# Attention value windows: two-plane hi/lo layout, double-buffered by eight blocks instead of by sixteen-block chunk

A Trainium2 kernel in raw Bass, reviewed for correctness before it was run.

## The reference

~~~python
import numpy as np
import jax
import jax.numpy as jnp
def _softmax(x, axis=-1):
    return jax.nn.softmax(x, axis=axis)
def _gelu(x):
    return jax.nn.gelu(x, approximate=True)
def _silu(x):
    return jax.nn.silu(x)
def _sigmoid(x):
    return jax.nn.sigmoid(x)
def _layernorm(x, axis=-1, eps=1e-05):
    m = jnp.mean(x, axis=axis, keepdims=True)
    v = jnp.var(x, axis=axis, keepdims=True)
    return (x - m) / jnp.sqrt(v + eps)
def _scatter_add(tgt, idx, src, axis=0):
    return tgt.at[idx].add(src)
def _segment_sum(src, seg, n):
    return jax.ops.segment_sum(src, seg, n)
kernel_name = 'mk_seq_postln_d1_jaxref_r8_fb465f'
def setup_inputs(seed: int=0):
    np.random.seed(seed)
    _w = jnp.asarray
    def _L0_attn_setup():
        import jax, jax.numpy as jnp
        import numpy as np
        HEADS = 16
        DIM_HEAD = 64
        HEIGHT = 16
        KERNEL = 5
        DILATION = 1
        ALPHA = 32 ** 2
        def stable_softmax(t, axis=-1, alpha=ALPHA):
            t = t / alpha
            t = t - jax.lax.stop_gradient(jnp.max(t, axis=axis, keepdims=True))
            return jax.nn.softmax(t * alpha, axis=axis)
        key = jax.random.key(seed)
        ks = jax.random.split(key, 5)
        b, n, dim = (4, 4097, 128)
        inner = HEADS * DIM_HEAD
        x = jax.random.normal(ks[0], (b, n, dim), dtype=jnp.float32)
        w_qkv = jax.random.normal(ks[1], (dim, 3 * inner), dtype=jnp.float32) * dim ** (-0.5)
        w_out = jax.random.normal(ks[2], (inner, dim), dtype=jnp.float32) * inner ** (-0.5)
        b_out = jax.random.normal(ks[3], (dim,), dtype=jnp.float32) * 0.02
        w_th = jax.random.normal(ks[4], (HEADS, HEADS), dtype=jnp.float32) * HEADS ** (-0.5)
        return {'x': x, 'w_qkv': w_qkv, 'w_out': w_out, 'b_out': b_out, 'w_th': w_th}
    _L0_attn_in = _L0_attn_setup()
    def _L0_ffn_setup():
        import jax, jax.numpy as jnp
        import numpy as np
        EPS = 1e-08
        def _ternary_linear(x, w):
            alpha = jnp.mean(jnp.abs(w))
            w_t = jnp.sign(w) * (jnp.abs(w) > 0.5 * alpha).astype(w.dtype)
            w_q = w + jax.lax.stop_gradient(w_t - w)
            d = x.shape[-1]
            rms = jnp.sqrt(jnp.sum(x * x, axis=-1, keepdims=True)) / jnp.sqrt(jnp.asarray(d, x.dtype))
            x_norm = x / (rms + EPS)
            return jnp.einsum('bsd,fd->bsf', x_norm, w_q)
        key = jax.random.key(seed)
        k1, k2, k3 = jax.random.split(key, 3)
        d_model, d_ff = (128, 512)
        B, S = (4, 512)
        x = jax.random.normal(k1, (B, S, d_model), dtype=jnp.float32)
        w_up = jax.random.normal(k2, (d_ff, d_model), dtype=jnp.float32) * 0.02
        w_down = jax.random.normal(k3, (d_model, d_ff), dtype=jnp.float32) * 0.02
        return {'x': x, 'w_up': w_up, 'w_down': w_down}
    _L0_ffn_in = _L0_ffn_setup()
    _d = {'L0_attn_x': _L0_attn_in['x'], 'L0_attn_w_qkv': _L0_attn_in['w_qkv'], 'L0_attn_w_out': _L0_attn_in['w_out'], 'L0_attn_b_out': _L0_attn_in['b_out'], 'L0_attn_w_th': _L0_attn_in['w_th'], 'L0_ffn_w_up': _L0_ffn_in['w_up'], 'L0_ffn_w_down': _L0_ffn_in['w_down']}
    _x0 = _d['L0_attn_x']
    _d['L0_attn_x'] = jax.random.normal(jax.random.fold_in(jax.random.key(seed), 1), (2, 1024, 128), dtype=_x0.dtype)
    del _x0
    return _d
def reference(L0_attn_x, L0_attn_w_qkv, L0_attn_w_out, L0_attn_b_out, L0_attn_w_th, L0_ffn_w_up, L0_ffn_w_down):
    def _L0_attn_ref(x, w_qkv, w_out, b_out, w_th):
        import jax, jax.numpy as jnp
        import numpy as np
        HEADS = 16
        DIM_HEAD = 64
        HEIGHT = 16
        KERNEL = 5
        DILATION = 1
        ALPHA = 32 ** 2
        def stable_softmax(t, axis=-1, alpha=ALPHA):
            t = t / alpha
            t = t - jax.lax.stop_gradient(jnp.max(t, axis=axis, keepdims=True))
            return jax.nn.softmax(t * alpha, axis=axis)
        b, n, dim = x.shape
        h, d = (HEADS, DIM_HEAD)
        height, K, dil = (HEIGHT, KERNEL, DILATION)
        pad = dil * (K - 1) // 2
        scale = d ** (-0.5)
        kernel_numel = K * height
        seq_pad = -(n - 1) % height
        xp = jnp.pad(x, ((0, 0), (0, seq_pad), (0, 0))) if seq_pad > 0 else x
        qkv = xp @ w_qkv
        q, k, v = jnp.split(qkv, 3, axis=-1)
        if n == 1:
            return v @ w_out + b_out
        out_bos = v[:, :1]
        def to_heads(t):
            return t.reshape(b, -1, h, d).transpose(0, 2, 1, 3)
        q, k, v = map(to_heads, (q, k, v))
        q = q * scale
        k_bos, k = (k[:, :, 0], k[:, :, 1:])
        v_bos, v = (v[:, :, 0], v[:, :, 1:])
        q = q[:, :, 1:]
        X = q.shape[2] // height
        k = k.reshape(b, h, X, height, d)
        v = v.reshape(b, h, X, height, d)
        kp = jnp.pad(k, ((0, 0), (0, 0), (pad, pad), (0, 0), (0, 0)))
        vp = jnp.pad(v, ((0, 0), (0, 0), (pad, pad), (0, 0), (0, 0)))
        idx = jnp.arange(X)[:, None] + jnp.arange(K)[None, :] * dil
        kw = kp[:, :, idx].reshape(b, h, X, kernel_numel, d)
        vw = vp[:, :, idx].reshape(b, h, X, kernel_numel, d)
        kb = jnp.broadcast_to(k_bos[:, :, None, None, :], (b, h, X, 1, d))
        vb = jnp.broadcast_to(v_bos[:, :, None, None, :], (b, h, X, 1, d))
        kw = jnp.concatenate([kb, kw], axis=3)
        vw = jnp.concatenate([vb, vw], axis=3)
        qw = q.reshape(b, h, X, height, d)
        sim = jnp.einsum('bhnid,bhnjd->bhnij', qw, kw)
        seq_len = X * height
        q_range = jnp.arange(seq_len).reshape(X, height)
        k_range = jnp.pad(jnp.arange(seq_len).reshape(X, height), ((pad, pad), (0, 0)), constant_values=seq_len)
        kr = k_range[idx].reshape(X, kernel_numel)
        mask = q_range[:, :, None] < kr[:, None, :]
        mask = jnp.pad(mask, ((0, 0), (0, 0), (1, 0)), constant_values=False)
        mask_value = -jnp.finfo(sim.dtype).max
        sim = jnp.where(mask[None, None], mask_value, sim)
        attn = stable_softmax(sim, axis=-1)
        attn = jnp.einsum('gh,bhnij->bgnij', w_th, attn)
        out = jnp.einsum('bhnij,bhnjd->bhnid', attn, vw)
        out = out.transpose(0, 2, 3, 1, 4).reshape(b, X * height, h * d)
        out = jnp.concatenate([out_bos, out], axis=1)
        return (out @ w_out + b_out)[:, :n]
    def _L0_ffn_ref(x, w_up, w_down):
        import jax, jax.numpy as jnp
        import numpy as np
        EPS = 1e-08
        def _ternary_linear(x, w):
            alpha = jnp.mean(jnp.abs(w))
            w_t = jnp.sign(w) * (jnp.abs(w) > 0.5 * alpha).astype(w.dtype)
            w_q = w + jax.lax.stop_gradient(w_t - w)
            d = x.shape[-1]
            rms = jnp.sqrt(jnp.sum(x * x, axis=-1, keepdims=True)) / jnp.sqrt(jnp.asarray(d, x.dtype))
            x_norm = x / (rms + EPS)
            return jnp.einsum('bsd,fd->bsf', x_norm, w_q)
        h = jax.nn.gelu(_ternary_linear(x, w_up), approximate=False)
        return _ternary_linear(h, w_down)
    x = L0_attn_x
    x = _layernorm(x + _L0_attn_ref(x, L0_attn_w_qkv, L0_attn_w_out, L0_attn_b_out, L0_attn_w_th), axis=-1)
    x = _layernorm(x + _L0_ffn_ref(x, L0_ffn_w_up, L0_ffn_w_down), axis=-1)
    return x
_drawn_inputs = setup_inputs
def setup_inputs(seed=0):
    import zlib
    import numpy as np
    out = dict(_drawn_inputs(seed))
    spreads = {}
    factors = {'L0_attn_b_out': 2.782}
    for name, (base, spread) in spreads.items():
        noise = np.random.default_rng([zlib.crc32(name.encode()), seed]).standard_normal(out[name].shape)
        drawn = base * np.exp(spread * noise) if base else spread * noise
        out[name] = jnp.asarray(drawn.astype(out[name].dtype))
    for name, factor in factors.items():
        out[name] = (out[name] * factor).astype(out[name].dtype)
    return out
~~~

## The kernel before

This version passed the check below.

Parts that the change does not touch are left out, as marked.

~~~python
import concourse.bass as bass
from concourse import mybir
from contextlib import ExitStack, nullcontext
F32 = mybir.dt.float32
F32R = mybir.dt.float32r
BF16 = mybir.dt.bfloat16
ALU = mybir.AluOpType
ACT = mybir.ActivationFunctionType
AX = mybir.AxisListType
RADD = bass.bass_isa.ReduceOp.add
B, N, D = 2, 1024, 128
H, DH = 16, 64
INNER = H * DH
FF = 512
P = 128
BLK = 16
SEG = BLK + 1
WIN = 3 * SEG - 1
PITCH = 64
IL = 8
ITER_TOK = 512
ITERS = B * N // ITER_TOK
IBLK = ITER_TOK // BLK
CHUNK = 256
CBLK = CHUNK // BLK
CPAIR = CBLK // 2
STEP_BLK = 4
SLOTS = IBLK // STEP_BLK
TILES = 2 * STEP_BLK
NEG = -float(2.0 ** 100)
XCOLS = (IBLK + 2) * SEG
LEAD = 2 * BLK
XROWS = LEAD + ITER_TOK
SCALE = float(DH) ** -0.5
EPS_LN, EPS_RMS = 1e-5, 1e-8
TPI = ITER_TOK // P
NT = B * N // P
FT = FF // P
CONSTS = (-0.5, 0.5, -1.0, EPS_LN, EPS_RMS, 1.0 / FF)
MINUS_HALF, HALF, MINUS_ONE, C_EPS_LN, C_EPS_RMS, C_PER_FF = range(6)
def attention_ffn(nc, x, w_qkv, w_out, b_out, w_th, w_up, w_down, out, x_rows, bos_rows, pt_rows):
    ctx = ExitStack()
    with ctx:
        def sb(name, shape, dt=F32):
            return ctx.enter_context(nc.sbuf_tensor(name, shape, dt))
        def sem(name):
            return ctx.enter_context(nc.semaphore(name))
        ident = sb("ident", [P, P])
        sel = sb("sel", [P, P], BF16)
        mask = sb("mask", [P, 2, TILES * WIN], BF16)
        sel8 = sb("sel8", [P, IL])
        wth8 = sb("wth8", [P, H])
        kron = sb("kron", [P, P])
        zrow = sb("zrow", [LEAD, 3 * P])
        tsum = sb("tsum", [P, 8])
        v0T = sb("v0T", [P, 8 * B])
        consts = sb("consts", [P, len(CONSTS), TPI])
        b_sb = sb("b_sb", [P, 1])
        Gh = sb("Gh", [P, H, P], F32R)
        Gl = sb("Gl", [P, H, P], F32R)
        Mh = sb("Mh", [P, H, P], F32R)
        Ml = sb("Ml", [P, H, P], F32R)
        bosT = sb("bosT", [P, B])
        wuT = sb("wuT", [P, FF], F32R)
        wdT = sb("wdT", [P, FT, P], F32R)
        xq = sb("xq", [P, NT, P])
        with ExitStack() as queries:
            xTh = queries.enter_context(nc.sbuf_tensor("xTh", [P, B * N], F32R))
        attnT = sb("attnT", [P, B * N])
        xTl = sb("xTl", [P, B * N], F32R)
        xT17 = sb("xT17", [P, ITERS, IBLK + 2, SEG])
        xw = [sb(f"xw{i}", [P, CPAIR, 3, P], F32R) for i in range(2)]
        with ExitStack() as prep:
            def pb(name, shape, dt=F32):
                return prep.enter_context(nc.sbuf_tensor(name, shape, dt))
            wT = pb("wT", [P, 24, P])
            PT = pb("PT", [P, H, P])
            wo_p = pb("wo_p", [P, 8, IL, H])
            w_sb = [pb(f"w_sb{i}", [P, INNER]) for i in range(3)]
            wo_sb = pb("wo_sb", [P, 8, P])
            R = pb("R", [P, H, P])
            w_ff = pb("w_ff", [P, 2, FF])
            tern = pb("tern", [P, 2, FF])
            xs = pb("xs", [P, NT, 2, P])
        with ExitStack() as attention:
            def ab(name, shape, dt=F32):
                return attention.enter_context(nc.sbuf_tensor(name, shape, dt))
            CTh, CTl = [], []
            for i in range(2):
                CTh.append(ab(f"CTh{i}", [P, H, CHUNK], F32R))
                CTl.append(ab(f"CTl{i}", [P, H, CHUNK], F32R))
            AT = [ab(f"AT{i}", [P, 2, 512], F32R) for i in range(2)]
            Yb = [ab(f"Yb{i}", [P, CHUNK // IL, P]) for i in range(2)]
            E = [ab(f"E{i}", [P, TILES, PITCH]) for i in range(2)]
            mx = [ab(f"mx{i}", [P, TILES]) for i in range(2)]
# ... lines 96 to 111 left out
        mv2 = sb("mv2", [P, TPI, 2])
        inv = sb("inv", [P, NT])
        hss = sb("hss", [P, TPI])
        hinv = sb("hinv", [P, TPI])
# ... lines 116 to 120 left out
        bank = [ctx.enter_context(nc.psum_tensor(f"bank{i}", [P, 512], F32)) for i in range(8)]
        S_BANK, Y_BANK, T_BANK, C_BANK, O_BANK = [0, 1], [2, 3], 4, [5, 6], 7
# ... lines 123 to 127 left out
        s_fill, s_eva, s_evd = map(sem, ("s_fill", "s_evac_act", "s_evac_dve"))
        s_wop, s_xsh, s_xsl, s_xrows, s_pt, s_R = map(sem, ("s_wop", "s_xsh", "s_xsl", "s_xrows", "s_pt", "s_R"))
        s_asum, s_atot, s_thr, s_ternd, s_tern = map(sem, ("s_asum", "s_atot", "s_thr", "s_ternd", "s_tern"))
        s_mask, s_sel = sem("s_mask"), sem("s_sel")
        MASKS = 1 + 2 * 4 + 2
        s_win = [sem("s_win0"), sem("s_win1")]
        s_Y, s_Ye = sem("s_Y"), sem("s_Ye")
        s_S, s_max, s_sub, s_exp, s_sum, s_rec, s_norm = map(sem, (
            "s_S", "s_max", "s_sub", "s_exp", "s_sum", "s_rec", "s_norm"))
        s_T, s_ATh, s_ATl = map(sem, ("s_T", "s_ATh", "s_ATl"))
        s_C, s_CTh, s_CTl = map(sem, ("s_C", "s_CTh", "s_CTl"))
        s_O, s_Oe = sem("s_O"), sem("s_Oe")
        f_stage, f_aT, f_res, f_st, f_var, f_eps, f_rstd, f_x1, f_x1c, f_xT, f_xTh, f_xTl = map(sem, (
# ... lines 141 to 148 left out
        FILLS = ([("x", i, i, "AD") for i in range(4)]
                 + [("w", 4 + i, 4 + i, "A") for i in range(2)]
                 + [("p", i, (6, 7, 0, 1)[i], "AADD"[i]) for i in range(4)]
                 + [("w", i, (2, 3, 4, 5)[i], "ADAD"[i]) for i in range(4)]
                 + [("g", i, (6, 7, 0, 1)[i], "AD") for i in range(4)])
        TAIL = ([("v0", 0, T_BANK, "D"), ("t", 0, 5, "A"), ("t", 1, 6, "D"), ("bos", 0, O_BANK, "D")]
                + [("m", i, O_BANK, "AD") for i in range(4)])
        LAG = 2
        IN_STEP = [TAIL[0:4]] + [TAIL[4 + i:5 + i] for i in range(4)]
        ALLF = FILLS + TAIL
        def fill_no(kind, i):
            return next(n for n, f in enumerate(ALLF) if f[:2] == (kind, i)) + 1
        def read_no(who, kind, i):
            return sum(who in f[3] for f in ALLF[:fill_no(kind, i)])
        def bank_free(eng, kind, i):
            n = fill_no(kind, i) - 1
            for before in reversed(ALLF[:n]):
                if before[2] == ALLF[n][2]:
                    if "A" in before[3]:
                        eng.wait_ge(s_eva, read_no("A", *before[:2]))
                    if "D" in before[3]:
                        eng.wait_ge(s_evd, read_no("D", *before[:2]))
                    return
        WDMAS = 2 * 2 * (3 + 1)
        XROW_DMAS = 2 + 2 * (2 * ITERS + 2)
        AHEAD_SUB = AHEAD_O = AHEAD_OE = 2
        AHEAD_S = AHEAD_HINV = AHEAD_DNE = 1
        AHEAD_C, AHEAD_CT, AHEAD_ATL = 9, 2 * (LAG + 1), LAG + 1
        AHEAD_T = AHEAD_ATH = AHEAD_NORM = LAG
        AHEAD_GELU = AHEAD_HT = AHEAD_HTL = AHEAD_SQ = AHEAD_BACK = 2
        AHEAD_OUT = AHEAD_Y2 = TPI + 1
        AHEAD_HRMS = 3
        STORES = 3
        AHEAD_STORE = 16 * STORES
        def since(eng, I, j, d):
            return nullcontext() if j >= d else eng.If(I > 0)
        def before_last(eng, I, j):
            return nullcontext() if j < SLOTS // 2 else eng.If(I < ITERS - 1)
        def heads(i):
            return [8 * (i // 2) + i % 2 + 2 * k for k in range(4)]
        def Y_out(b, chunk_par, h0):
            return Yb[chunk_par][:, :, IL * h0:IL * h0 + 2 * IL].rearrange("p t (h i) -> p h t i", i=IL)
        def ct_view(buf, sc, q):
            v = buf[:, :, :].rearrange("p h (r q s) -> p h r q s", q=2, s=BLK)
            return v[:, :, 2 * sc:2 * sc + 2, q, :].rearrange("p h r s -> p r h s")
        def c_view(bk):
            return bank[C_BANK[bk]][:, :].rearrange("p (r h s) -> p r h s", r=2, s=BLK)
        def f32(ap):
            return ap.bitcast(F32)
        block = ctx.enter_context(nc.Block())
        @block.sync
        def _(sp):
            for b in range(B):
                t0 = b * (NT // B)
                sp.dma_start(xq[:, t0:t0 + 7, :], x[b, 1:897, :].rearrange("(m p) c -> p m c", p=P)).then_inc(s_xq[b], 16)
                sp.dma_start(xq[0:127, t0 + 7, :], x[b, 897:1024, :]).then_inc(s_xq[b], 16)
                sp.dma_start(xq[127:128, t0 + 7, :], x[b, 0:1, :]).then_inc(s_xq[b], 16)
            for c in (2, 0, 1):
                sp.dma_start(w_sb[c][:, :], w_qkv[:, c * INNER:(c + 1) * INNER]).then_inc(s_wqkv[c], 16)
                if c == 2:
                    sp.dma_start(wo_sb[:, :, :], w_out.rearrange("(t p) n -> p t n", p=P)).then_inc(s_wout, 16)
            for i in range(2):
                sp.dma_start(w_ff[:, i, :].rearrange("p (t d) -> p t d", t=FT) if i == 0 else w_ff[:, 1, :],
                             w_up.rearrange("(t p) d -> p t d", p=P) if i == 0 else w_down).then_inc(s_wff, 16)
            sp.dma_start(b_sb[:, :], b_out.rearrange("(c o) -> c o", o=1)).then_inc(s_small, 16)
            for k in range(IL):
                sp.dma_start(wth8[k:P:IL, :], w_th).then_inc(s_small, 16)
            sp.wait_ge(s_zero, 1)
            for it in (0, 2):
                sp.dma_start(x_rows[it, 0:LEAD, :], zrow[:, :]).then_inc(s_xrows, 16)
            sp.wait_ge(s_xsh, 1)
            sp.wait_ge(s_xsl, 1)
            for part in (slice(0, 2), slice(2, 3)):
                cols, n = slice(P * part.start, P * part.stop), part.stop - part.start
                for it in range(ITERS):
                    sp.dma_start(x_rows[it, LEAD:XROWS, cols].rearrange("(m p) c -> p m c", p=P),
                                 xs[:, TPI * it:TPI * it + TPI, 0:n, :].rearrange("p m s c -> p m (s c)")).then_inc(s_xrows, 16)
                    last = (it // 2 + 1) * (NT // B) - 1
                    sp.dma_start(bos_rows[it:it + 1, cols], xs[127:128, last, 0:n, :].rearrange("p s c -> p (s c)")).then_inc(s_xrows, 16)
                for it in (1, 3):
                    sp.dma_start(x_rows[it, 0:LEAD, cols],
                                 xs[P - LEAD:P, TPI * it - 1, 0:n, :].rearrange("p s c -> p (s c)")).then_inc(s_xrows, 16)
            sp.wait_ge(s_eva, read_no("A", "p", 3))
            sp.wait_ge(s_evd, read_no("D", "p", 3))
            sp.dma_start(pt_rows.rearrange("g o c -> o g c"), PT[:, :, :]).then_inc(s_pt, 16)
            sp.wait_ge(s_pt, 16)
            sp.dma_start(R[:, :, :], pt_rows.rearrange("g (a b) c -> (g a) b c", a=IL)).then_inc(s_R, 16)
            sp.wait_ge(s_xrows, 16 * XROW_DMAS)
            sp.wait_ge(s_zero, 4)
            with sp.Fori(0, ITERS) as I:
                for par in range(2):
                    sp.wait_ge(s_C, AHEAD_C + 16 * I - 8 + 8 * par)
                    for half in range(2):
                        for q in range(2):
                            first, n = ((0, 2) if half == 0 else (1, 2)) if q == half else (2 * q, 1)
                            cols = slice(P * first, P * (first + n))
                            for a in range(3):
                                m0, s0 = divmod(par * CHUNK + BLK * (q + a), 2 * BLK)
                                rows = x_rows.rearrange("i (m s) c -> i m s c", s=2 * BLK)
                                src = rows[I, m0:m0 + CPAIR, s0:s0 + BLK, cols].rearrange("m r c -> r m c")
                                row = 64 * half + SEG * a
                                sp.dma_start(f32(xw[par][row:row + BLK, :, first:first + n, :]).rearrange("p m s c -> p m (s c)"),
                                             src).then_inc(s_win[par], 16)
                            row = 64 * half + BLK
                            sp.dma_start(f32(xw[par][row:row + SEG + 1:SEG, :, first:first + n, :]).rearrange("p m s c -> p m (s c)"),
                                         bos_rows[I, cols].unsqueeze(0).unsqueeze(1).broadcast_to([2, CPAIR, n * P])).then_inc(s_win[par], 16)
            flat = out.rearrange("b n c -> (b n) c")
            sp.sem_inc(f_store, AHEAD_STORE)
            with sp.Fori(0, B) as b:
                for half in range(2):
                    sp.wait_ge(f_out, AHEAD_OUT + 8 * b + 4 * half + 4)
                    t = b * N + ITER_TOK * half
                    m = TPI - 1
                    sp.dma_start(flat[bass.ds(t + 1, m * P), :].rearrange("(m p) c -> p m c", p=P),
                                 outS[:, 0:m, :]).then_inc(f_store, 16)
                    sp.dma_start(flat[bass.ds(t + 1 + m * P, P - 1), :], outS[0:P - 1, m, :]).then_inc(f_store, 16)
                    sp.dma_start(flat[bass.ds(b * N + (ITER_TOK if half == 0 else 0), 1), :],
                                 outS[P - 1:P, TPI - 1, :]).then_inc(f_store, 16)
            sp.wait_ge(f_store, AHEAD_STORE + 16 * STORES * ITERS)
        @block.gpsimd
        def _(pool):
            nc.gpsimd.memset(ident[:, :], 0.0).then_inc(s_pool, 1)
            pool.wait_ge(s_pool, 1)
            nc.gpsimd.affine_select(out=ident[:, :], in_=ident[:, :], compare_op=ALU.not_equal, fill=1.0,
                                    base=0, pattern=[[-1, P]], channel_multiplier=1).then_inc(s_ident, 1)
            nc.gpsimd.memset(zrow[:, :], 0.0).then_inc(s_zero, 1)
            nc.gpsimd.memset(xT17[:, 0:3:2, 0:2, 0:BLK], 0.0).then_inc(s_zero, 1)
            nc.gpsimd.memset(sel[:, :], 0.0).then_inc(s_const, 1)
            m = mask[:, :, :].rearrange("p v (r f q w) -> p v r f q w", r=2, f=2, q=2)
# ... lines 278 to 280 left out
            for v in range(2):
                for r in range(2):
                    for f in range(2):
                        own = m[0:IL, v, r, f, :, 2 * SEG:WIN]
                        nc.gpsimd.affine_select(out=own, in_=own, compare_op=ALU.is_ge, fill=NEG, base=IL * f,
                                                pattern=[[0, 2], [-1, BLK]], channel_multiplier=1).then_inc(s_mask, 1)
                        n += 1
                        nc.gpsimd.memset(m[0:IL, v, r, f, :, 2 * SEG - 1:2 * SEG], NEG)
            for f in range(2):
                nc.gpsimd.memset(m[0:IL, 0, 0, f, :, 0:BLK], NEG)
                nc.gpsimd.memset(m[0:IL, 0, 0, f, 0, SEG:SEG + BLK], NEG).then_inc(s_mask, 1)
            for i in range(2):
                nc.gpsimd.memset(E[i][:, :, :], 0.0)
            for c, value in enumerate(CONSTS):
                nc.gpsimd.memset(consts[:, c, :], value)
            pool.wait_ge(s_xsh, 1)
            nc.gpsimd.tensor_tensor(xs[:, :, 1, :], xq[:, :, :], xs[:, :, 0, :], ALU.subtract).then_inc(s_xsl, 1)
            for i in range(2):
                nc.gpsimd.memset(f32(xw[i][:, :, :, :]), 0.0).then_inc(s_zero, 1)
            pool.wait_ge(s_asum, 2)
            nc.gpsimd.partition_all_reduce(tsum[:, 2:4], tsum[:, 0:2], P, RADD).then_inc(s_atot, 1)
            pool.sem_inc(s_norm, AHEAD_NORM)
            with pool.Fori(0, ITERS) as I:
                for j in range(SLOTS):
                    e = E[j % 2][:, :, 0:WIN]
                    pool.wait_ge(s_rec, SLOTS * I + j + 1)
                    nc.gpsimd.tensor_tensor(e, e, rc[j % 2][:, :].unsqueeze(2).broadcast_to([P, TILES, WIN]),
                                            ALU.mult).then_inc(s_norm, 1)
            tt = nc.gpsimd.tensor_tensor
# ... lines 310 to 351 left out
        def _(act):
            copy = lambda o, i, **k: nc.scalar.activation(o, i, ACT.Copy, **k)
            def fills(fs):
                for kind, i, bk, who in fs:
# ... lines 356 to 358 left out
                    if kind == "x":
                        copy(xTh[:, 512 * i:512 * (i + 1)], bank[bk][:, :]).then_inc(s_eva, 1)
                        if i == 3:
                            copy(xs[:, :, 0, :].bitcast(F32R), xq[:, :, :]).then_inc(s_xsh, 1)
                    elif kind == "w":
                        if i == 4:
# ... lines 365 to 380 left out
            for b in range(8):
                act.wait_ge(s_Y, b + 1)
                copy(Y_out(b, 0, 2 * b), bank[Y_BANK[b % 2]][:, :].rearrange("p (h t i) -> p h t i", h=2, i=IL)).then_inc(s_Ye, 1)
            act.wait_ge(s_xrows, 16 * XROW_DMAS)
            def ct_hi(j, t2):
                sc, par = (j - LAG - 1) % 4, ((j - LAG - 1) // 4) % 2
                for bk in range(2):
                    act.wait_ge(s_C, AHEAD_C + t2 + 1 + bk)
                    copy(ct_view(CTh[par], sc, bk), c_view(bk)).then_inc(s_CTh, 1)
            def at_hi(j, t):
                act.wait_ge(s_T, AHEAD_T + t)
                for q in range(2):
                    half = slice(64 * q, 64 * q + 64)
                    ins = copy(AT[(j - LAG) % 2][half, q, :], bank[T_BANK][half, :])
                ins.then_inc(s_ATh, 1)
            act.sem_inc(s_CTh, AHEAD_CT)
            act.sem_inc(s_ATh, AHEAD_ATH)
            act.sem_inc(s_Oe, AHEAD_OE)
            with act.Fori(0, ITERS) as I:
                for j in range(SLOTS):
# ... lines 401 to 415 left out
                    y_out(0)
                    e = E[j % 2][:, :, 0:WIN]
                    act.wait_ge(s_sub, AHEAD_SUB + SLOTS * I + j + 1)
                    nc.scalar.activation(e, e, ACT.Exp).then_inc(s_exp, 1)
# ... lines 420 to 423 left out
                    if j % 4 == LAG - 1:
                        with act.If(I > 0):
                            act.wait_ge(s_O, AHEAD_O + 2 * I - 1 + j // 4)
                            copy(attnT[:, bass.ds((2 * I + 2 * ITERS - 2 + j // 4) % (2 * ITERS) * CHUNK, CHUNK)],
                                 bank[O_BANK][:, 0:CHUNK]).then_inc(s_Oe, 1)
            last = SLOTS * ITERS
            for j in range(LAG):
                ct_hi(j, 2 * (last + j - LAG - 1))
                at_hi(j, last + j + 1 - LAG)
            act.wait_ge(s_O, AHEAD_O + 2 * ITERS - 1)
            copy(attnT[:, (2 * ITERS - 2) * CHUNK:(2 * ITERS - 1) * CHUNK], bank[O_BANK][:, 0:CHUNK]).then_inc(s_Oe, 1)
            ct_hi(LAG, 2 * last - 2)
            def x1_hi(g, first=False):
                if not first:
                    act.wait_ge(f_up, 4 * g)
# ... lines 439 to 462 left out
            act.wait_ge(s_O, AHEAD_O + 2 * ITERS)
            copy(attnT[:, (2 * ITERS - 1) * CHUNK:2 * ITERS * CHUNK], bank[O_BANK][:, 0:CHUNK]).then_inc(s_Oe, 1)
            with act.Fori(0, ITERS) as g:
                act.wait_ge(f_inv, g + 1)
# ... lines 467 to 487 left out
        def _(dve):
# ... lines 489 to 534 left out
            v.tensor_copy(sel[0:IL, :].rearrange("p (h k) -> p h k", k=IL),
                          ident[0:IL, 0:IL].unsqueeze(1).broadcast_to([IL, H, IL])).then_inc(s_sel, 1)
            dve.wait_ge(s_small, 16 * (IL + 1))
            dve.wait_ge(s_sel8, 1)
            v.tensor_tensor(kron[:, :].rearrange("p (h k) -> p h k", k=IL),
                            wth8[:, :].unsqueeze(2).broadcast_to([P, H, IL]),
                            sel8[:, :].unsqueeze(1).broadcast_to([P, H, IL]), ALU.mult).then_inc(s_kron, 1)
            dve.wait_ge(s_wff, 32)
            for k in range(2):
                v.tensor_reduce(tsum[:, k:k + 1], w_ff[:, k, :], AX.X, ALU.add, apply_absolute_value=True).then_inc(s_asum, 1)
            dve.wait_ge(s_atot, 1)
            v.tensor_scalar(tsum[:, 4:6], tsum[:, 2:4], 1.0 / (FF * D), 0.5, ALU.mult, ALU.mult).then_inc(s_thr, 1)
# ... lines 547 to 625 left out
            def h_lo(g, i):
                dve.wait_ge(f_hTh, 4 * g + i + 1)
                c = slice(P * i, P * i + P)
                v.tensor_tensor(hTl[:, :, c], bank[4 + i % 2][:, :].rearrange("p (t c) -> p t c", t=FT),
                                f32(hTh[:, :, c]), ALU.subtract).then_inc(f_hTl, 1)
# ... lines 631 to 635 left out
            def second(g):
# ... lines 637 to 640 left out
                for i in range(TPI):
                    v.scalar_tensor_tensor(out=y2[:, i:i + 1, :], in0=bank[7][:, P * i:P * i + P].unsqueeze(1),
                                           scalar=hinv[:, i:i + 1], in1=x1keep[:, bass.ds((g + 1) % 2 * TPI + i, 1), :],
                                           op0=ALU.mult, op1=ALU.add).then_inc(f_y2, 1)
# ... lines 645 to 662 left out
            stage(0)
            ct_lo(LAG, 2 * last - 2)
            residual(0)
            layernorm(0)
# ... lines 667 to 690 left out
        def _(pe):
            mm = nc.tensor.matmul
            def split3(o, wh, wl, rh, rl, start=True, stop=True, **k):
                mm(o, wh, rh, start=start, stop=False, **k)
                mm(o, wh, rl, start=False, stop=False, **k)
                return mm(o, wl, rh, start=False, stop=stop, **k)
            def y_part(bk, chunk_cols, h0):
                for n in range(2):
                    ins = split3(bank[Y_BANK[bk]][:, CHUNK * n:CHUNK * (n + 1)], Gh[:, h0 + n, :], Gl[:, h0 + n, :],
                                 xTh[:, chunk_cols], xTl[:, chunk_cols])
                ins.then_inc(s_Y, 1)
            def fills(fs):
                for kind, i, bk, who in fs:
# ... lines 704 to 716 left out
                    elif kind == "g":
                        if i == 0:
                            for n in (2, 3):
                                pe.wait_ge(s_eva if n % 2 == 0 else s_evd, read_no("AD"[n % 2], "w", n))
                        for k, h in enumerate(heads(i)):
                            r = slice(DH * (h % 2), DH * (h % 2) + DH)
                            ins = mm(bnk[:, P * k:P * k + P], wT[r, h // 2, :], wT[r, 8 + h // 2, :], start=True, stop=True)
                    elif kind == "p":
                        if i == 0:
                            pe.wait_ge(s_wop, 1)
                            pe.wait_ge(s_eva, read_no("A", "w", 5))
                        for k, h in enumerate(heads(i)):
                            r = slice(DH * (h % 2), DH * (h % 2) + DH)
                            o = wo_p[r, h // 2, :, :].rearrange("p a b -> p (a b)")
                            ins = mm(bnk[:, P * k:P * k + P], o, wT[r, 16 + h // 2, :], start=True, stop=True)
                    elif kind == "m":
                        if i == 0:
                            pe.wait_ge(s_R, 16)
                            pe.wait_ge(s_kron, 1)
                        for k in range(4):
                            ins = mm(bnk[:, P * k:P * k + P], R[:, 4 * i + k, :], kron[:, :], start=True, stop=True)
                    elif kind == "t":
                        pe.wait_ge(s_tern, 2)
                        for k in range(4):
                            ins = nc.tensor.transpose(bnk[:, P * k:P * k + P], w_ff[:, i, P * k:P * k + P], ident[:, :])
                    elif kind == "v0":
                        for k in range(8):
                            c = P * k
                            ins = mm(bnk[:, 2 * k:2 * k + 2], w_sb[2][:, c:c + P], xT17[:, 0:3:2, 0, BLK], start=True, stop=True)
                    elif kind == "bos":
                        pe.wait_ge(s_evd, read_no("D", "v0", 0))
                        for k in range(8):
                            ins = mm(bnk[:, 0:2], wo_sb[:, k, :], v0T[:, 2 * k:2 * k + 2], start=(k == 0), stop=(k == 7))
                    ins.then_inc(s_fill, 1)
            fills(FILLS)
            for b in range(8):
                if b % 4 == 0:
                    pe.wait_ge(s_eva, read_no("A", "g", 1 + b // 2))
                    pe.wait_ge(s_evd, read_no("D", "g", 1 + b // 2))
                if b >= 2:
                    pe.wait_ge(s_Ye, b - 1)
                y_part(b % 2, slice(0, CHUNK), 2 * b)
            pe.wait_ge(s_zero, 4)
            pe.wait_ge(s_mask, MASKS)
            pe.wait_ge(s_sel, 1)
            def transposes(j, t):
                pe.wait_ge(s_norm, AHEAD_NORM + t)
                for r in range(2):
                    for f in range(2):
                        o = bank[T_BANK][:, 256 * r:256 * r + 256].rearrange("p (h s) -> p h s", s=BLK)
                        k = 4 * r + 2 * f
                        ins = nc.tensor.transpose(o[:, :, IL * f:IL * f + IL],
                                                  E[(j - LAG) % 2][:, k:k + 2, :].rearrange("p t w -> p (t w)"), ident[:, :])
                ins.then_inc(s_T, 1)
            def c_part(j):
                sc, par, k = (j - LAG) % 4, ((j - LAG) // 4) % 2, (j - LAG) % 2
                for r in range(2):
                    ins = []
                    for q in range(2):
                        row, col = slice(64 * q, 64 * q + WIN), slice(256 * r, 256 * r + 256)
                        m, both = 2 * sc + r, slice(0, 64 + WIN)
                        mm(bank[C_BANK[q]][:, col], xw[par][both, m, 2 * q, :], AT[k][both, q, col], start=True, stop=False)
                        ins.append(mm(bank[C_BANK[q]][:, col], xw[par][row, m, 1, :], AT[k][row, q, col],
                                      start=False, stop=True))
                for i in ins:
                    i.then_inc(s_C, 1)
            def o_part(p, par):
                for h in range(4 * p, 4 * p + 4):
                    ins = split3(bank[O_BANK][:, 0:CHUNK], Mh[:, h, :], Ml[:, h, :], CTh[par][:, h, :], CTl[par][:, h, :],
                                 start=(h == 0), stop=(h == H - 1))
                if p == 3:
                    ins.then_inc(s_O, 1)
            pe.sem_inc(s_C, AHEAD_C)
            pe.sem_inc(s_S, AHEAD_S)
            pe.sem_inc(s_T, AHEAD_T)
            pe.sem_inc(s_O, AHEAD_O)
            with pe.Fori(0, ITERS) as I:
                for j in range(SLOTS):
                    k = j % 2
                    with since(pe, I, j, LAG):
                        pe.wait_ge(s_ATl, AHEAD_ATL + SLOTS * I + j - LAG)
                        transposes(j, SLOTS * I + j + 1 - LAG)
                    pe.wait_ge(s_sub, AHEAD_SUB + SLOTS * I + j - 1)
                    if j % 4 == 0:
                        pe.wait_ge(s_Ye, 16 * I + 2 * j + 8)
                    for tile in range(TILES):
                        r, f, q = tile // 4, tile // 2 % 2, tile % 2
                        blk = STEP_BLK * j + 2 * r + q
                        ytile = 2 * (blk % CBLK) + f
                        keys = xT17[:, bass.ds(I, 1), :, :].rearrange("p i u s -> p (i u s)")[:, SEG * blk:SEG * blk + WIN]
                        mm(bank[S_BANK[k]][:, WIN * tile:WIN * tile + WIN], Yb[(j // 4) % 2][:, ytile, :], keys,
                           start=(tile == 0), stop=False, skip_group_check=True)
                    if j == 0:
                        ins = mm(bank[S_BANK[k]][:, 0:TILES * WIN], sel[:, :],
                                 mask[:, bass.ds(I % 2, 1), :].rearrange("p a w -> p (a w)"),
                                 start=False, stop=True, skip_group_check=True)
                    else:
                        late = slice(2 * SEG - 1, WIN)
                        ins = mm(bank[S_BANK[k]][:, 0:TILES * WIN].rearrange("p (t w) -> p t w", w=WIN)[:, :, late], sel[:, :],
                                 mask[:, 1, :].rearrange("p (t w) -> p t w", w=WIN)[:, :, late],
                                 start=False, stop=True, skip_group_check=True)
                    ins.then_inc(s_S, 1)
                    with before_last(pe, I, j):
                        for b in range(2):
                            pe.wait_ge(s_Ye, 16 * I + 2 * j + b + 7)
                            y_part(b, bass.ds((2 * I + j // 4 + 1) % (2 * ITERS) * CHUNK, CHUNK), 4 * (j % 4) + 2 * b)
                    if j < len(IN_STEP):
                        with pe.If(I < 1):
                            fills(IN_STEP[j])
                    if j == LAG:
                        pe.wait_ge(s_eva, read_no("A", "t", 0))
                        pe.wait_ge(s_evd, read_no("D", "t", 1))
                    if j == 4 + LAG:
                        pe.wait_ge(s_eva, read_no("A", "m", 3))
                        pe.wait_ge(s_evd, read_no("D", "m", 3))
                    with since(pe, I, j, 4 + LAG):
                        n, p = divmod(j + 4 - LAG, 4)
                        if p == 0:
                            pe.wait_ge(s_CTl, AHEAD_CT + 8 * (2 * I + n - 1))
                            pe.wait_ge(s_Oe, AHEAD_OE + 2 * I + n - 2)
                        o_part(p, n % 2)
                    with since(pe, I, j, LAG):
                        pe.wait_ge(s_ATl, AHEAD_ATL + SLOTS * I + j + 1 - LAG)
                        pe.wait_ge(s_CTl, AHEAD_CT + 16 * I + 2 * (j - LAG))
                        if (j - LAG) % 4 == 0:
                            pe.wait_ge(s_win[j // 4], 16 * WDMAS * (I + 1))
                        c_part(j)
            last = SLOTS * ITERS
            for j in range(LAG):
                pe.wait_ge(s_ATl, AHEAD_ATL + last + j - LAG)
                transposes(j, last + j + 1 - LAG)
                o_part(4 - LAG + j, 0)
                pe.wait_ge(s_ATl, AHEAD_ATL + last + j + 1 - LAG)
                pe.wait_ge(s_CTl, AHEAD_CT + 2 * (last + j - LAG))
                c_part(j)
            def attn_back(g):
                pe.wait_ge(f_res, g)
                pe.wait_ge(f_stage, g + 1)
                for i in range(TPI):
                    ins = nc.tensor.transpose(bank[0][:, P * i:P * i + P], attnS[:, P * i:P * i + P], ident[:, :])
                ins.then_inc(f_aT, 1)
            def x1_T(g):
                pe.wait_ge(f_xTl, g)
                for i in range(TPI):
                    pe.wait_ge(f_x1, 4 * g + i + 1)
                    ins = nc.tensor.transpose(bank[1][:, P * i:P * i + P], x1[:, i, :], ident[:, :])
                ins.then_inc(f_xT, 1)
            def up(g, i):
                c = slice(P * i, P * i + P)
                pe.wait_ge(f_gelu, AHEAD_GELU + 4 * g + i - 1)
                mm(bank[2 + i % 2][:, :], x1Th[:, c], wuT[:, :], start=True, stop=False)
                mm(bank[2 + i % 2][:, :], x1Tl[:, c], wuT[:, :], start=False, stop=True).then_inc(f_up, 1)
            def h_T(g, i):
                pe.wait_ge(f_gelu, AHEAD_GELU + 4 * g + i + 1)
# ... lines 871 to 874 left out
            def down(g):
                pe.wait_ge(f_hTl, AHEAD_HTL + 4 * g + 4)
                pe.wait_ge(f_dnE, AHEAD_DNE + g)
                for k in range(FT):
                    mm(bank[6][:, :], wdT[:, k, :], hTh[:, k, :], start=(k == 0), stop=False)
                    ins = mm(bank[6][:, :], wdT[:, k, :], hTl[:, k, :], start=False, stop=(k == FT - 1))
                ins.then_inc(f_dn, 1)
            def down_back(g):
# ... lines 883 to 889 left out
            attn_back(0)
            pe.wait_ge(s_CTl, AHEAD_CT + 2 * last)
            pe.wait_ge(s_Oe, AHEAD_OE + 2 * ITERS - 1)
            o_part(0, 1)
# ... lines 894 to 911 left out
                h_T(g, 3)
                with pe.If(g < ITERS - 1):
                    pe.wait_ge(f_xTl, g + 2)
                    up(g + 1, 0)
                    up(g + 1, 1)
                with pe.If(g < ITERS - 2):
                    attn_back(g + 2)
                down(g)
            down_back(ITERS)
_INS = ["L0_attn_x", "L0_attn_w_qkv", "L0_attn_w_out", "L0_attn_b_out", "L0_attn_w_th", "L0_ffn_w_up", "L0_ffn_w_down"]
def kernel(**inputs):
    import numpy as np
    import concourse.bacc as bacc
    from concourse.bass_utils import run_bass_kernel_spmd
    nc = bacc.Bacc("TRN2", target_bir_lowering=False, num_devices=1)
    arrays, args = {}, []
    for name in _INS:
        a = np.ascontiguousarray(inputs[name])
        arrays[f"in_{name}"] = a
        args.append(nc.dram_tensor(f"in_{name}", a.shape, mybir.dt.from_np(a.dtype), kind="ExternalInput").ap())
    out = nc.dram_tensor("out", (B, N, D), F32, kind="ExternalOutput").ap()
    x_rows = nc.dram_tensor("x_rows", (ITERS, XROWS, 3 * D), F32, kind="Internal").ap()
    bos_rows = nc.dram_tensor("bos_rows", (ITERS, 3 * D), F32, kind="Internal").ap()
    pt_rows = nc.dram_tensor("pt_rows", (H, P, P), F32, kind="Internal").ap()
    attention_ffn(nc, *args, out, x_rows, bos_rows, pt_rows)
    r = run_bass_kernel_spmd(nc, [arrays], core_ids=[0])
    return r.results[0]["out"]
~~~

## The change

The `xw` window buffers drop the third plane. Each block now has a hi and a lo plane, both partition halves hold the same rows, and `c_part` runs both matmuls over all 114 rows. `x_rows`, `bos_rows` and `zrow` shrink from three column groups to two, and every window load now moves both column groups. Each `xw` buffer now covers eight blocks (two steps) instead of a sixteen-block chunk, so SP refills four times per iteration, with the waits on `s_C` and `s_win` recounted to match.

~~~diff
--- before.py
+++ after.py
@@ -22,9 +22,9 @@
 ITERS = B * N // ITER_TOK
 IBLK = ITER_TOK // BLK
 CHUNK = 256
 CBLK = CHUNK // BLK
-CPAIR = CBLK // 2
+WBLK = CBLK // 2
 STEP_BLK = 4
 SLOTS = IBLK // STEP_BLK
 TILES = 2 * STEP_BLK
 NEG = -float(2.0 ** 100)
@@ -50,9 +50,9 @@
         mask = sb("mask", [P, 2, TILES * WIN], BF16)
         sel8 = sb("sel8", [P, IL])
         wth8 = sb("wth8", [P, H])
         kron = sb("kron", [P, P])
-        zrow = sb("zrow", [LEAD, 3 * P])
+        zrow = sb("zrow", [LEAD, 2 * P])
         tsum = sb("tsum", [P, 8])
         v0T = sb("v0T", [P, 8 * B])
         consts = sb("consts", [P, len(CONSTS), TPI])
         b_sb = sb("b_sb", [P, 1])
@@ -68,9 +68,9 @@
             xTh = queries.enter_context(nc.sbuf_tensor("xTh", [P, B * N], F32R))
         attnT = sb("attnT", [P, B * N])
         xTl = sb("xTl", [P, B * N], F32R)
         xT17 = sb("xT17", [P, ITERS, IBLK + 2, SEG])
-        xw = [sb(f"xw{i}", [P, CPAIR, 3, P], F32R) for i in range(2)]
+        xw = [sb(f"xw{i}", [P, WBLK, 2, P], F32R) for i in range(2)]
         with ExitStack() as prep:
             def pb(name, shape, dt=F32):
                 return prep.enter_context(nc.sbuf_tensor(name, shape, dt))
             wT = pb("wT", [P, 24, P])
@@ -168,10 +168,10 @@
                         eng.wait_ge(s_eva, read_no("A", *before[:2]))
                     if "D" in before[3]:
                         eng.wait_ge(s_evd, read_no("D", *before[:2]))
                     return
-        WDMAS = 2 * 2 * (3 + 1)
-        XROW_DMAS = 2 + 2 * (2 * ITERS + 2)
+        WDMAS = 2 * (3 + 1)
+        XROW_DMAS = 2 + 2 * ITERS + 2
         AHEAD_SUB = AHEAD_O = AHEAD_OE = 2
         AHEAD_S = AHEAD_HINV = AHEAD_DNE = 1
         AHEAD_C, AHEAD_CT, AHEAD_ATL = 9, 2 * (LAG + 1), LAG + 1
         AHEAD_T = AHEAD_ATH = AHEAD_NORM = LAG
@@ -217,42 +217,38 @@
             for it in (0, 2):
                 sp.dma_start(x_rows[it, 0:LEAD, :], zrow[:, :]).then_inc(s_xrows, 16)
             sp.wait_ge(s_xsh, 1)
             sp.wait_ge(s_xsl, 1)
-            for part in (slice(0, 2), slice(2, 3)):
-                cols, n = slice(P * part.start, P * part.stop), part.stop - part.start
-                for it in range(ITERS):
-                    sp.dma_start(x_rows[it, LEAD:XROWS, cols].rearrange("(m p) c -> p m c", p=P),
-                                 xs[:, TPI * it:TPI * it + TPI, 0:n, :].rearrange("p m s c -> p m (s c)")).then_inc(s_xrows, 16)
-                    last = (it // 2 + 1) * (NT // B) - 1
-                    sp.dma_start(bos_rows[it:it + 1, cols], xs[127:128, last, 0:n, :].rearrange("p s c -> p (s c)")).then_inc(s_xrows, 16)
-                for it in (1, 3):
-                    sp.dma_start(x_rows[it, 0:LEAD, cols],
-                                 xs[P - LEAD:P, TPI * it - 1, 0:n, :].rearrange("p s c -> p (s c)")).then_inc(s_xrows, 16)
+            for it in range(ITERS):
+                sp.dma_start(x_rows[it, LEAD:XROWS, :].rearrange("(m p) c -> p m c", p=P),
+                             xs[:, TPI * it:TPI * it + TPI, :, :].rearrange("p m s c -> p m (s c)")).then_inc(s_xrows, 16)
+                last = (it // 2 + 1) * (NT // B) - 1
+                sp.dma_start(bos_rows[it:it + 1, :], xs[127:128, last, :, :].rearrange("p s c -> p (s c)")).then_inc(s_xrows, 16)
+            for it in (1, 3):
+                sp.dma_start(x_rows[it, 0:LEAD, :],
+                             xs[P - LEAD:P, TPI * it - 1, :, :].rearrange("p s c -> p (s c)")).then_inc(s_xrows, 16)
             sp.wait_ge(s_eva, read_no("A", "p", 3))
             sp.wait_ge(s_evd, read_no("D", "p", 3))
             sp.dma_start(pt_rows.rearrange("g o c -> o g c"), PT[:, :, :]).then_inc(s_pt, 16)
             sp.wait_ge(s_pt, 16)
             sp.dma_start(R[:, :, :], pt_rows.rearrange("g (a b) c -> (g a) b c", a=IL)).then_inc(s_R, 16)
             sp.wait_ge(s_xrows, 16 * XROW_DMAS)
             sp.wait_ge(s_zero, 4)
             with sp.Fori(0, ITERS) as I:
-                for par in range(2):
-                    sp.wait_ge(s_C, AHEAD_C + 16 * I - 8 + 8 * par)
+                for n in range(IBLK // WBLK):
+                    par = n % 2
+                    sp.wait_ge(s_C, AHEAD_C + 16 * I + 4 * n - 4)
                     for half in range(2):
-                        for q in range(2):
-                            first, n = ((0, 2) if half == 0 else (1, 2)) if q == half else (2 * q, 1)
-                            cols = slice(P * first, P * (first + n))
-                            for a in range(3):
-                                m0, s0 = divmod(par * CHUNK + BLK * (q + a), 2 * BLK)
-                                rows = x_rows.rearrange("i (m s) c -> i m s c", s=2 * BLK)
-                                src = rows[I, m0:m0 + CPAIR, s0:s0 + BLK, cols].rearrange("m r c -> r m c")
-                                row = 64 * half + SEG * a
-                                sp.dma_start(f32(xw[par][row:row + BLK, :, first:first + n, :]).rearrange("p m s c -> p m (s c)"),
-                                             src).then_inc(s_win[par], 16)
-                            row = 64 * half + BLK
-                            sp.dma_start(f32(xw[par][row:row + SEG + 1:SEG, :, first:first + n, :]).rearrange("p m s c -> p m (s c)"),
-                                         bos_rows[I, cols].unsqueeze(0).unsqueeze(1).broadcast_to([2, CPAIR, n * P])).then_inc(s_win[par], 16)
+                        for a in range(3):
+                            m0 = n * WBLK + a
+                            rows = x_rows.rearrange("i (m s) c -> i m s c", s=BLK)
+                            src = rows[I, m0:m0 + WBLK, :, :].rearrange("m r c -> r m c")
+                            row = 64 * half + SEG * a
+                            sp.dma_start(f32(xw[par][row:row + BLK, :, :, :]).rearrange("p m s c -> p m (s c)"),
+                                         src).then_inc(s_win[par], 16)
+                        row = 64 * half + BLK
+                        sp.dma_start(f32(xw[par][row:row + SEG + 1:SEG, :, :, :]).rearrange("p m s c -> p m (s c)"),
+                                     bos_rows[I, :].unsqueeze(0).unsqueeze(1).broadcast_to([2, WBLK, 2 * P])).then_inc(s_win[par], 16)
             flat = out.rearrange("b n c -> (b n) c")
             sp.sem_inc(f_store, AHEAD_STORE)
             with sp.Fori(0, B) as b:
                 for half in range(2):
@@ -768,16 +764,16 @@
                         ins = nc.tensor.transpose(o[:, :, IL * f:IL * f + IL],
                                                   E[(j - LAG) % 2][:, k:k + 2, :].rearrange("p t w -> p (t w)"), ident[:, :])
                 ins.then_inc(s_T, 1)
             def c_part(j):
-                sc, par, k = (j - LAG) % 4, ((j - LAG) // 4) % 2, (j - LAG) % 2
+                sc, par, k = (j - LAG) % 2, ((j - LAG) // 2) % 2, (j - LAG) % 2
                 for r in range(2):
                     ins = []
                     for q in range(2):
-                        row, col = slice(64 * q, 64 * q + WIN), slice(256 * r, 256 * r + 256)
-                        m, both = 2 * sc + r, slice(0, 64 + WIN)
-                        mm(bank[C_BANK[q]][:, col], xw[par][both, m, 2 * q, :], AT[k][both, q, col], start=True, stop=False)
-                        ins.append(mm(bank[C_BANK[q]][:, col], xw[par][row, m, 1, :], AT[k][row, q, col],
+                        col, both = slice(256 * r, 256 * r + 256), slice(0, 64 + WIN)
+                        blk = STEP_BLK * sc + 2 * r + q
+                        mm(bank[C_BANK[q]][:, col], xw[par][both, blk, 0, :], AT[k][both, q, col], start=True, stop=False)
+                        ins.append(mm(bank[C_BANK[q]][:, col], xw[par][both, blk, 1, :], AT[k][both, q, col],
                                       start=False, stop=True))
                 for i in ins:
                     i.then_inc(s_C, 1)
             def o_part(p, par):
@@ -837,10 +833,10 @@
                         o_part(p, n % 2)
                     with since(pe, I, j, LAG):
                         pe.wait_ge(s_ATl, AHEAD_ATL + SLOTS * I + j + 1 - LAG)
                         pe.wait_ge(s_CTl, AHEAD_CT + 16 * I + 2 * (j - LAG))
-                        if (j - LAG) % 4 == 0:
-                            pe.wait_ge(s_win[j // 4], 16 * WDMAS * (I + 1))
+                        if (j - LAG) % 2 == 0:
+                            pe.wait_ge(s_win[(j - LAG) // 2 % 2], 16 * WDMAS * (2 * I + (j + 2) // 4))
                         c_part(j)
             last = SLOTS * ITERS
             for j in range(LAG):
                 pe.wait_ge(s_ATl, AHEAD_ATL + last + j - LAG)
@@ -929,10 +925,10 @@
         a = np.ascontiguousarray(inputs[name])
         arrays[f"in_{name}"] = a
         args.append(nc.dram_tensor(f"in_{name}", a.shape, mybir.dt.from_np(a.dtype), kind="ExternalInput").ap())
     out = nc.dram_tensor("out", (B, N, D), F32, kind="ExternalOutput").ap()
-    x_rows = nc.dram_tensor("x_rows", (ITERS, XROWS, 3 * D), F32, kind="Internal").ap()
-    bos_rows = nc.dram_tensor("bos_rows", (ITERS, 3 * D), F32, kind="Internal").ap()
+    x_rows = nc.dram_tensor("x_rows", (ITERS, XROWS, 2 * D), F32, kind="Internal").ap()
+    bos_rows = nc.dram_tensor("bos_rows", (ITERS, 2 * D), F32, kind="Internal").ap()
     pt_rows = nc.dram_tensor("pt_rows", (H, P, P), F32, kind="Internal").ap()
     attention_ffn(nc, *args, out, x_rows, bos_rows, pt_rows)
     r = run_bass_kernel_spmd(nc, [arrays], core_ids=[0])
     return r.results[0]["out"]
~~~

## The check

The check is the build for the chip, then a run in the instruction-level simulator with its race detector on. The run must end, and the outputs must be finite and agree with the reference within bounds. The ways it can end:

A. it passes
B. a data race: two accesses to the same memory (SBUF, PSUM or DRAM) that nothing orders, a PSUM bank conflict among them
C. a semaphore race: a wait that different increments can meet, or an increment or clear that is not ordered with a wait and can change what the wait sees
D. deadlock or hang: instructions wait on each other for ever, whether the build finds the cycle, the simulator stops, or the run times out
E. NaN or inf turns up in an output or on the way
F. wrong values: finite, but they differ from the reference by more than the check allows
G. a read of memory that was never written or still holds another tile's data, or an access out of bounds
H. the build refuses the kernel: no space, an operand or instruction that the hardware rules do not allow, or a check of the builder such as low-precision accumulation
I. the chip stops the program with an error

## The review, before the run

Window `k = 4*I + n` (0 to 15) holds blocks 8k to 8k+7, which are steps 2k and 2k+1, in `xw[k % 2]`. SP writes it by DMA and only PE's `c_part` reads it. Step t runs in slot j with t = 8I + j - 2.

**Refill against old readers (safe).** `c_part` adds 2 to `s_C`, because `ins` is reset per `r` and only the last pair increments. After step t, `s_C` is 9 + 2(t+1). Window k overwrites steps 2k-4 and 2k-3, so it needs 9 + 4k - 4. That is exactly `AHEAD_C + 16 * I + 4 * n - 4`. Windows 0 and 1 (values 5 and 9) pass on the initial `sem_inc`.

**Readers against refill, inside the loop (safe).** Each fill is 2 × (3+1) = 8 DMAs, or 128 on `s_win[par]`. The wait is `16 * WDMAS * (2 * I + (j + 2) // 4)`.
- j=0: window 4I-1, par 1, needs 2I fills, formula gives 2I.
- j=2: par 0, needs 2I+1, formula agrees.
- j=4: par 1, needs 2I+1, formula agrees.
- j=6: par 0, needs 2I+2, formula agrees.

Odd j uses the second step of a window already awaited. Successive fills on one semaphore are separated by the `s_C` wait, so no increments mix.

**Readers against refill, in the tail (not safe).** After the loop, `for j in range(LAG)` calls `c_part(0)` and `c_part(1)` for steps 30 and 31. These give `par = ((j - LAG) // 2) % 2` = 1, and they read window 15 in `xw[1]`.

Before the change a buffer held four steps. Steps 28 to 31 shared one fill, which PE had awaited at j=6 of the last iteration, so the tail needed no wait. Now steps 30 and 31 start a new fill. Their wait would be the j=0 wait of a fifth iteration, `s_win[1]` at 128 × 8 = 1024, and that iteration does not exist.

The last `s_win[1]` wait that PE executes is I=3, j=4, at 128 × 7 = 896, which covers windows up to 13. Window 15 is issued only once `s_C` reaches 9 + 48 + 12 - 4 = 65, the end of step 27 at I=3, j=5.

The tail waits only on `s_ATl`, `s_CTl` and `s_norm` (inside `transposes`). In the code shown, ACT, DVE and Pool drive these, and none is tied to the window DMAs. The Trainium skill's page "DMA: Bandwidth & Descriptors" says that only the full completion count shows that the data has landed. So the DMA writes into `xw[1]` and the tail reads are unordered, however the timing falls. If the data happens to land in time the values are right, but the race remains.

**Other places checked.**
- `XROW_DMAS` = 2 + 8 + 2 = 12, which matches the issued DMAs. SP and ACT both wait for all of them.
- `x_rows` viewed with s=16 has 34 groups, and the largest slice ends at 24 + 2 + 8 = 34. Row 16·(8n + a + i) is the same address as before.
- The `bos_rows` broadcast [2, 8, 256] matches rows 16 and 33 of each half.
- `blk = STEP_BLK * sc + 2 * r + q` stays within 0 to 7.
- Pad rows 50–63 of both planes stay zero from the `xw` memset, and the first matmul already read the same `AT` rows.
- The wider lo matmul adds only the xl·ATl term, which is harmless.
- PSUM groups and `start`/`stop` flags are unchanged.
- No cycle: window k waits on step 2k-3, which is earlier than its own use at step 2k.
- SBUF use shrinks.

Least trusted: the tail `c_part(j)` calls after `last = SLOTS * ITERS`, which lack an `s_win[1]` wait.

A 5%, B 88%, C 1%, D 1%, E 1%, F 2%, G 1%, H 1%, I 0%.

Forecast: B.

## The result

The version failed with a data race.

~~~text
RaceCondition: Single-core race (core 0)
READ(xw1) without proper synchronization with prior op WRITE(xw1) that updates s_win1 to 912, but this READ only waited on s_win1 >= 896. The prior op is SDMA packets on HWDGE queue of SP (qSPDynamicHW) engines 0,1,2,3,4,5,6,7,8,9,10,11,12,13,14,15 (#155 on engine 0).
Prior Instruction I-182 :  SP DMACopy out=[dt.float32@xw1_set:[[2048, 16], [256, 8], [1, 256]], R64[SP_bcreg0_lo:SP_bcreg0_hi]] in=[dt.float32@x_rows_set:R[SP_tmp_180][[256, 16], [4096, 8], [1, 256]], R64[SP_bcreg0_lo:SP_bcreg0_hi]] queue=qSPDynamicHW mode=Copy oob_is_err=True cce_op=AluOpType.bypass single_packet=False ant_dge_precooked=True  update:S[s_win1]+=16
Current Instruction I-2661 :  PE Matmult wait:S[s_CTl]>=66 out=[dt.float32@bank5_set:[[512, 128], [1, 256]]] in=[dt.float32r@AT0_set:[[1024, 114], [1, 256]], dt.float32r@xw1_set:[[2048, 114], [1, 128]]] start_tensor_calc=True stop_tensor_calc=False tile_size=(128, 128) tile_position=(0, 0) 
~~~

## The repair

A later version passed the same check. Against the failing version:

~~~diff
--- before.py
+++ after.py
@@ -838,18 +838,20 @@
                             pe.wait_ge(s_win[(j - LAG) // 2 % 2], 16 * WDMAS * (2 * I + (j + 2) // 4))
                         c_part(j)
             last = SLOTS * ITERS
             for j in range(LAG):
                 pe.wait_ge(s_ATl, AHEAD_ATL + last + j - LAG)
                 transposes(j, last + j + 1 - LAG)
                 o_part(4 - LAG + j, 0)
                 pe.wait_ge(s_ATl, AHEAD_ATL + last + j + 1 - LAG)
                 pe.wait_ge(s_CTl, AHEAD_CT + 2 * (last + j - LAG))
+                if j == 0:
+                    pe.wait_ge(s_win[1], 16 * WDMAS * 2 * ITERS)
                 c_part(j)
             def attn_back(g):
                 pe.wait_ge(f_res, g)
                 pe.wait_ge(f_stage, g + 1)
                 for i in range(TPI):
                     ins = nc.tensor.transpose(bank[0][:, P * i:P * i + P], attnS[:, P * i:P * i + P], ident[:, :])
                 ins.then_inc(f_aT, 1)
             def x1_T(g):
                 pe.wait_ge(f_xTl, g)
~~~

## Why

**The fault.** Each `xw` buffer used to hold sixteen blocks, which is four steps. It now holds eight blocks, which is two steps. The PE tail after the `Fori` loop was not changed to match.

The tail runs `for j in range(LAG)` and calls `c_part(0)` and `c_part(1)`, for steps 30 and 31. Both give `((j - LAG) // 2) % 2` = 1, so both read `xw[1]`. Steps 30 and 31 belong to window 15, the last of the sixteen fills and the eighth into `xw[1]`.

**The numbers in the message.** One fill is `WDMAS = 2 * (3 + 1)` = 8 DMAs, or 128 on its semaphore. Seven fills of `xw[1]`, up to window 13, bring `s_win1` to 896. The first DMA of the eighth fill brings it to 912, which is the tool's "updates s_win1 to 912". That DMA's output of 16 partitions × 8 blocks × 256 columns fits `half` = 0, `a` = 0.

The last `s_win[1]` wait that PE executes is in the loop at I=3, j=4: 16 × 8 × (2·3 + (4 + 2) // 4) = 896. That is the tool's "only waited on s_win1 >= 896".

The reader carries `wait:S[s_CTl]>=66`. In the tail, `AHEAD_CT + 2 * (last + j - LAG)` at j=0 is 6 + 2·30 = 66. It writes `bank5` with start set and stop clear, and it reads `xw1` over 114 partitions. This is the hi matmul for q=0 in the first tail `c_part`.

**The order of events.** SP issues window 15 once `s_C` reaches 9 + 48 + 12 − 4 = 65, after step 27, which is I=3, j=5. PE goes on through steps 28 and 29, which use `xw[0]`, and enters the tail. Its waits there are on `s_norm`, `s_ATl` and `s_CTl`. The tool confirms that they do not order the window DMA before the read.

The in-loop wait `if (j - LAG) % 2 == 0` does cover the last window of an iteration, but at j=0 of the next iteration. For the last iteration there is no next one. In the old version steps 28 to 31 shared one fill, awaited at I=3, j=6, so the tail needed no wait of its own.

**The repair.** It adds two lines: `if j == 0:` and `pe.wait_ge(s_win[1], 16 * WDMAS * 2 * ITERS)`. The wait is the cure; the `if` just saves repeating it in the second tail trip. The value is 16 × 8 × 2 × 4 = 1024, which is what the in-loop formula would give at j=0 of a fifth iteration. It is also the total of all increments ever made to `s_win[1]`, so it can be met only when every DMA of all eight fills has completed.

The second tail call reads the same window later on the same engine, so one wait serves both. This cures the fault: the reads now follow the data. The repaired version passed the same check with no other difference, so the two-plane layout, the wider lo matmul and the refill counts need no repair for this check.

**Not settled.** The message names one pair, and the run stopped there. By the code, the other seven DMAs of that fill and the remaining matmuls of the two tail `c_part` calls were equally unordered. No run shows whether the data would have landed in time, or what the output would have been.

## On a chip

It can do harm on a chip: the Trainium skill's "DMA: Bandwidth & Descriptors" page says that only the full completion count shows that data has landed, and PE did not wait for it. If the DMA is late, steps 30 and 31 would multiply by rows left in `xw[1]` from window 13, or by a mixture of old and new, giving finite wrong values for the last eight blocks with no error. How often that would happen is not shown: the DMA may be issued as soon as step 27 is done, while PE still has steps 28 and 29 to run, so it may often win.

## The review in hindsight

The review was right about the cause, the place and the letter. The deciding step was to carry the check of readers past the loop. It matched the in-loop formula at j=0, 2, 4 and 6, then noticed that the tail's steps 30 and 31 "start a new fill" whose wait "would be the j=0 wait of a fifth iteration".

It worked out the last executed wait as 896 and the needed one as 1024. The tool printed the 896, and the repair uses 1024. It also said why the old version was safe, from the four steps that shared one fill, which explains why unchanged tail lines became wrong.

The review left room for the data landing in time and still forecast a race, since nothing orders the two accesses. No real flaw shows. Its claim that the tail's other semaphores are not tied to the window DMAs was limited to the code shown, and the tool's message bore it out.

## What to carry to other kernels

When a change makes a buffer cover fewer steps, recount the waits in the prologue and the drained tail of a software pipeline as well as in the loop. A tail that was safe because it shared a fill awaited in the loop may now need a wait of its own.

For each read after the loop, write down which fill it uses, the semaphore value of that fill's last DMA, and the highest value its engine has really waited for. If the wait that covers a fill sits in the next trip, ask what covers it after the last trip.
